# A change to a kernel

A Trainium2 kernel in Tile. Each change is traced through the code before it is run; then its result is given, and at the end why.

## The inputs

From the reference program:

~~~python
kernel_name = 'mk_conv_attn_hybrid_d4_conv_nchw128_47cbc8'
~~~

The reference program's inputs, by name, type and shape:

~~~text
x: float32 [8, 128, 16, 16]
L0_conv_W: float32 [128, 128, 3, 3]
L1_conv_ln_w: float32 [128]
L1_conv_ln_b: float32 [128]
L1_conv_in_proj_w: float32 [512, 128]
L1_conv_conv_w_f: float32 [256, 1, 4]
L1_conv_conv_b_f: float32 [256]
L1_conv_xproj_w_f: float32 [40, 256]
L1_conv_dtproj_w_f: float32 [256, 8]
L1_conv_dtproj_b_f: float32 [256]
L1_conv_A_log_f: float32 [256, 16]
L1_conv_D_f: float32 [256]
L1_conv_conv_w_b: float32 [256, 1, 4]
L1_conv_conv_b_b: float32 [256]
L1_conv_xproj_w_b: float32 [40, 256]
L1_conv_dtproj_w_b: float32 [256, 8]
L1_conv_dtproj_b_b: float32 [256]
L1_conv_A_log_b: float32 [256, 16]
L1_conv_D_b: float32 [256]
L1_conv_conv_w_s: float32 [256, 1, 4]
L1_conv_conv_b_s: float32 [256]
L1_conv_xproj_w_s: float32 [40, 256]
L1_conv_dtproj_w_s: float32 [256, 8]
L1_conv_dtproj_b_s: float32 [256]
L1_conv_A_log_s: float32 [256, 16]
L1_conv_D_s: float32 [256]
L1_conv_out_proj_w: float32 [128, 256]
L1_conv_fuse1_w: float32 [128, 256, 3, 3]
L1_conv_fuse1_b: float32 [128]
L1_conv_fuse2_w: float32 [128, 256, 3, 3]
L1_conv_fuse2_b: float32 [128]
L2_attn_Wq: float32 [128, 128]
L2_attn_Wk: float32 [128, 128]
L2_attn_Wv: float32 [128, 128]
L2_attn_qn_w: float32 [128]
L2_attn_qn_b: float32 [128]
L2_attn_kn_w: float32 [128]
L2_attn_kn_b: float32 [128]
L2_ffn_router_w: float32 [128, 8]
L2_ffn_router_b: float32 [8]
L2_ffn_expert_w: float32 [8, 128, 128]
L2_ffn_expert_b: float32 [8, 128]
L3_attn_tok_W: float32 [128, 128]
L3_attn_tok_b: float32 [128]
L3_attn_ln1_g: float32 [8, 128]
L3_attn_ln1_b: float32 [8, 128]
L3_attn_Wq: float32 [8, 128, 128]
L3_attn_bq: float32 [8, 128]
L3_attn_Wk: float32 [8, 128, 128]
L3_attn_bk: float32 [8, 128]
L3_attn_Wv: float32 [8, 128, 128]
L3_attn_bv: float32 [8, 128]
L3_attn_Wo: float32 [8, 128, 128]
L3_attn_bo: float32 [8, 128]
L3_attn_ln2_g: float32 [8, 128]
L3_attn_ln2_b: float32 [8, 128]
L3_attn_W1: float32 [8, 128, 512]
L3_attn_b1: float32 [8, 512]
L3_attn_W2: float32 [8, 512, 128]
L3_attn_b2: float32 [8, 128]
L3_attn_proj: float32 [8, 44, 16]
L3_attn_enc_lin_W: float32 [128, 10]
L3_attn_enc_lin_b: float32 [10]
L3_attn_dec_lin_W: float32 [10, 128]
L3_attn_dec_lin_b: float32 [128]
L3_ffn_sigma: float32 [16]
L3_ffn_phi: float32 [4096, 16]
L3_ffn_M_u: float32 [4, 3, 128, 128]
L3_ffn_M_phi_plus: float32 [4, 16, 128, 128]
L3_ffn_M_phi_minus: float32 [4, 16, 128, 128]
L3_ffn_log_weights: float32 [4]
L3_ffn_gumbel: float32 [4]
~~~

## The kernel

This version passes the check below. Parts that the changes do not touch are left out, as marked.

~~~python
import math
from contextlib import ExitStack
import numpy as np
import concourse.bacc as bacc
import concourse.bass as bass
import concourse.tile as tile
from concourse import bass_utils, mybir
F32 = mybir.dt.float32
AF = mybir.ActivationFunctionType
ALU = mybir.AluOpType
AX = mybir.AxisListType
PSUM = bass.MemoryType.PSUM
P = 128
B = 8
L = 256
NT = B * L
BLK = 512
NBLK = NT // BLK
DI = 256
NST = 16
DTR = 8
NPROJ = DTR + 2 * NST
BRANCHES = ("f", "b", "s")
NE = 8
NL = 8
NH = 8
DH = 16
M = 44
HM = NH * M
PAIR = 2 * M
NPAIR = NH // 2
PD = 2 * DH
DFF = 512
LAT = 10
KEPS = 1e-4
RATIO = M ** -0.5
NK = 16
FRACS = (1, 2, 4, 8)
TAPS = 3
LN_EXP = "natural_log_exp_and_others"
GELU = "gelu_and_others"
LW = {}
# ... lines 43 to 45 left out
LW_COLS = LW["f"].stop
# ... lines 47 to 50 left out
def _fixed_pos_emb(dim, n):
    inv = (1.0 / 10000.0 ** (np.arange(0, dim, 2, dtype=np.float32) / np.float32(dim))).astype(np.float32)
    s = np.arange(n, dtype=np.float32)[:, None] * inv[None, :]
    return np.concatenate([np.sin(s), np.cos(s)], axis=-1).astype(np.float32)
def _constants():
# ... lines 56 to 66 left out
    c["sin"] = np.tile(np.repeat(lpe[:, : DH // 2], 2, axis=-1).T, (NH, 1)) * np.where(p % 2, -1.0, 1.0).astype(np.float32)[:, None]
    c["cos"] = np.tile(np.repeat(lpe[:, DH // 2 :], 2, axis=-1).T, (NH, 1))
    c["more"] = np.isin(p % FG, MORE).astype(np.float32)[:, None]
    c["rev8"] = np.tile(np.arange(NE, 0, -1, dtype=np.float32), (P, 1))
    c["rev4"] = np.tile(np.arange(4, 0, -1, dtype=np.float32), (P, 1))
    return c
def _columns(parts):
    at, n = {}, 0
    for k, a in parts.items():
        at[k] = (n, n + a.shape[1])
        n += a.shape[1]
    return at
def _vectors(x):
    v = {}
    def col(name, a):
        a = np.asarray(a)
        v[name] = a.reshape(-1, P).T if a.size >= P else np.pad(a.reshape(-1, 1), ((0, P - a.size), (0, 0)))
# ... lines 84 to 102 left out
def _rows(x):
    r = {
        "router_b": x["L2_ffn_router_b"],
        "sigma": x["L3_ffn_sigma"],
        "logw": x["L3_ffn_log_weights"],
        "gumbel": x["L3_ffn_gumbel"],
    }
    return {k: np.asarray(a).reshape(1, -1) for k, a in r.items()}
def _conv_weight(w):
    return np.asarray(w).reshape(P, 2, P, 9).transpose(2, 1, 3, 0)
def _weights(x):
# ... lines 114 to 145 left out
    T = np.zeros((P, NK, 2, HL + 1), np.float32)
# ... lines 147 to 153 left out
class Env:
    def __init__(self, ctx, tc, dram, cols):
# ... lines 156 to 158 left out
        pool = ctx.enter_context(tc.tile_pool(name="shared", bufs=1))
        self.pool = pool
        self.cst = pool.tile([P, dram["cst"].shape[1]], F32, tag="cst", name="cst")
        self.vecs = pool.tile([P, dram["vecs"].shape[1]], F32, tag="vecs", name="vecs")
        self.rows = pool.tile([P, dram["rows"].shape[1]], F32, tag="rows", name="rows")
        self.mean = pool.tile([P, P], F32, tag="mean", name="mean")
        self.ones = pool.tile([P, P], F32, tag="ones", name="ones")
        self.eps = pool.tile([P, 1], F32, tag="eps", name="eps")
        self.sg = pool.tile([P, NK], F32, tag="sg", name="sg")
# ... lines 168 to 170 left out
        self.center = pool.tile([P, P], F32, tag="center", name="center")
        self.X = pool.tile([P, NT], F32, tag="X", name="X")
        self.early = ExitStack()
        early = self.early.enter_context(tc.tile_pool(name="early", bufs=1))
        self.w = {
            k: (pool if k in ("tok", "enc", "dec") else early).tile(
# ... lines 177 to 180 left out
        self.diag = early.tile([P, 3, 2, 5, P], F32, tag="diag", name="diag")
    def load_shared(self):
        nc = self.nc
        nc.scalar.dma_start(self.cst, self.dram["cst"])
        nc.scalar.dma_start(self.vecs, self.dram["vecs"])
        nc.scalar.dma_start(self.rows, self.dram["rows"].partition_broadcast(P))
    def load_weights(self):
        for k, t in self.w.items():
            self.nc.sync.dma_start(t, self.dram[k])
    def c(self, name):
        a, b = self.cols["cst"][name]
        return self.cst[:, a:b]
    def v(self, name, i=0):
        a, _ = self.cols["vecs"][name]
        return self.vecs[:, a + i : a + i + 1]
    def vs(self, name):
        a, b = self.cols["vecs"][name]
        return self.vecs[:, a:b]
    def r(self, name):
        a, b = self.cols["rows"][name]
        return self.rows[:, a:b]
    def ln_exp(self):
        self.tc.keep_in_program_order(self.nc.scalar.preload_act_table_set(LN_EXP))
    def mm(self, out, lhsT, rhs, start=True, stop=True):
        self.nc.tensor.matmul(out, lhsT=lhsT, rhs=rhs, start=start, stop=stop)
class Tables:
    def __init__(self, E):
        self.E = E
        self.at = len(E.nc.cur_bb.bb.instructions)
        self.last = None
    def use(self, name):
        ins = self.E.nc.scalar.preload_act_table_set(name).ins
        traced = self.E.nc.cur_bb.bb.instructions
        for i in traced[self.at :]:
            if i is ins or i.engine != ins.engine:
                continue
            self._order(ins, i)
            if self.last is not None:
                self._order(i, self.last)
        if self.last is not None:
            self._order(ins, self.last)
        self.at, self.last = len(traced), ins
    def _order(self, late, early):
        info = mybir.DependencyInfo(mybir.DependencyClass.NoSync, mybir.DependencyReason.DATA)
        self.E.tc.add_manual_dep(late, early.name, info, reason="tables")
def bc(ap, axis, n):
    a = ap.unsqueeze(axis)
    shape = list(a.shape)
    shape[axis] = n
    return a.to_broadcast(shape)
def blk(i):
    return slice(i * BLK, (i + 1) * BLK)
FG = 32
NG = P // FG
MAX_TAPS = (0, 2, 4, 6, 8)
MORE_TAPS = (7,)
MORE = tuple(r for r in range(FG) if r % 5 in (0, 2))
JOINED = (0, 2)
JOIN = tuple(r for r in range(FG) if r % 5 in (1, 3))
def adder_layer(E):
    nc, tc = E.nc, E.tc
    with ExitStack() as ctx:
        p = ctx.enter_context(tc.tile_pool(name="l0", bufs=1))
        accp = ctx.enter_context(tc.tile_pool(name="l0acc", bufs=3))
        absp = ctx.enter_context(tc.tile_pool(name="l0abs", bufs=4))
        po = ctx.enter_context(tc.tile_pool(name="l0po", bufs=2, space=PSUM))
        ps = ctx.enter_context(tc.tile_pool(name="l0ps", bufs=2, space=PSUM))
        x = p.tile([P, B, L], F32, tag="x", name="x0")
# ... lines 249 to 251 left out
        w = p.tile([P, 9, P], F32, tag="w", name="w0")
        nc.sync.dma_start(w, E.dram["adder"])
        E.load_weights()
        sel1 = p.tile([P, 2 * FG - 1], F32, tag="sel1", name="sel1")
        sel2 = p.tile([P, 2 * FG - 1], F32, tag="sel2", name="sel2")
# ... lines 257 to 259 left out
        neg = p.tile([P, 2, FG], F32, tag="neg", name="neg")
# ... lines 261 to 264 left out
        pad = p.tile([P, B, 18, 18], F32, tag="pad", name="pad0")
        nc.gpsimd.memset(pad, 0.0)
        s1 = p.tile([P, B], F32, tag="s1", name="s1")
        nc.vector.tensor_reduce(s1, x, AX.X, ALU.add)
        mu = ps.tile([P, B], F32, tag="st", name="mu0")
        E.mm(mu, E.c("group"), s1)
        xc = p.tile([P, B, L], F32, tag="xc", name="xc0")
        nc.vector.tensor_tensor(xc, x, bc(mu[:, :], 2, L), ALU.subtract)
        s2 = p.tile([P, B], F32, tag="s2", name="s2")
        for b in range(B):
            sq = accp.tile([P, L], F32, tag="sq", name="sq0")
            nc.scalar.activation(sq, xc[:, b, :], AF.Square, accum_out=s2[:, b : b + 1])
        var = ps.tile([P, B], F32, tag="st", name="var0")
        E.mm(var, E.c("group"), s2)
        rs = p.tile([P, B], F32, tag="rs", name="rs0")
        nc.scalar.activation(rs, var, AF.Sqrt, bias=E.eps)
# ... lines 281 to 288 left out
        for kw in range(3):
            t = p.tile([P, B, 18 * 16], F32, tag=f"sh{kw}", name=f"sh{kw}")
            nc.gpsimd.tensor_copy(t.rearrange("p b (h w) -> p b h w", w=16), pad[:, :, :, kw : kw + 16])
            shifted.append(t)
        nc.gpsimd.tensor_sub(E.center, E.c("ident"), E.mean)
        diagonals(E)
        def tap(k):
            kh, kw = divmod(k, 3)
            return shifted[kw][:, :, kh * 16 : kh * 16 + L]
        def add(out, lhsT, src, start, stop):
            for i in range(NBLK):
                E.mm(out[i * FG : (i + 1) * FG, :], lhsT, src[:, 2 * i : 2 * i + 2, :], start, stop)
        px = ps.tile([P, BLK], F32, tag="px", name="px0")
        for k in MAX_TAPS + MORE_TAPS:
            add(px, neg[:, int(k in MORE_TAPS), :], tap(k), k == MAX_TAPS[0], k == MORE_TAPS[-1])
        xsum = p.tile([P, BLK], F32, tag="xsum", name="xsum")
        nc.scalar.copy(xsum, px)
        wsum = []
        for taps in (MAX_TAPS, MORE_TAPS):
            pw = ps.tile([P, 1], F32, tag="st", name="wsum")
            for k in taps:
                E.mm(pw, w[:, k, :], E.ones[:, 0:1], start=k == taps[0], stop=k == taps[-1])
            sb = p.tile([P, 1], F32, tag=f"wsum{len(wsum)}", name="wsum_sb")
            nc.scalar.copy(sb, pw)
            wsum.append(sb)
        wall = p.tile([P, 1], F32, tag="wall", name="wall")
        nc.vector.scalar_tensor_tensor(wall, wsum[1], E.c("more"), wsum[0], ALU.mult, ALU.add)
        sums = p.tile([P, NG, BLK], F32, tag="sums", name="sums")
        total = p.tile([P, NBLK, BLK], F32, tag="total", name="total")
        for g in range(NG):
            out = po.tile([P, BLK], F32, tag="o", name="o")
            for r in range(FG):
# ... lines 321 to 323 left out
                for k in range(9):
# ... lines 325 to 328 left out
                    d = absp.tile([P, B, L], F32, tag="dv" if k in maxima else "da", name="d")
# ... lines 330 to 346 left out
UB = 2
UT = UB * L
NPAIRS = B // UB
CN = 2
NCH = NST // CN
SHARE = 2
LATER = None
def mamba_layer(E):
    tc = E.tc
    with ExitStack() as ctx:
        F = _Fuse(E, ctx)
        with ExitStack() as inner:
            _scans(E, inner, F)
        F.psum = ctx.enter_context(tc.tile_pool(name="l1fps", bufs=4, space=PSUM, reuse_waits="tile"))
# ... lines 361 to 372 left out
def diagonals(E):
    for k, s in enumerate(BRANCHES):
        for h in range(2):
            for j in range(4):
                E.nc.gpsimd.tensor_scalar_mul(E.diag[:, k, h, j, :], E.c("ident"), E.v("cw" + s, 4 * h + j))
            E.nc.gpsimd.tensor_scalar_mul(E.diag[:, k, h, 4, :], E.c("ident"), E.v("D" + s, h))
class _Chain:
    def __init__(self, steps):
        self.steps, self.cut, self.done = steps, False, False
# ... lines 382 to 394 left out
def _scans(E, ctx, F):
    nc, tc = E.nc, E.tc
    w_x, w_dt = E.w["xproj"], E.w["dtproj"]
    one = ctx.enter_context(tc.tile_pool(name="l1one", bufs=1, reuse_waits="tile"))
    two = ctx.enter_context(tc.tile_pool(name="l1two", bufs=2, reuse_waits="tile"))
    three = ctx.enter_context(tc.tile_pool(name="l1three", bufs=3, reuse_waits="tile"))
    scratch = ctx.enter_context(tc.tile_pool(name="l1dram", bufs=2, space=bass.MemoryType.DRAM))
    pda = ctx.enter_context(tc.tile_pool(name="l1pda", bufs=1, space=PSUM, reuse_waits="tile"))
    ps = ctx.enter_context(tc.tile_pool(name="l1ps", bufs=1, space=PSUM, reuse_waits="tile"))
    F.psum = ps
    ident = E.c("ident")
    xn, us = {}, {}
    neg_a = one.tile([P, 3, 2 * NST], F32, tag="neg_a", name="neg_a")
    das = [pda.tile([P, UB, L], F32, tag=f"da{j}", name=f"da{j}") for j in range(3)]
    E.ln_exp()
    def norm(p):
# ... lines 411 to 414 left out
        xc = one.tile([P, UT], F32, tag="ln_xc", name="ln_xc")
        nc.scalar.copy(xc, pxc)
        rstd = one.tile([P, UT], F32, tag="ln_rstd", name="ln_rstd")
# ... lines 418 to 422 left out
        nc.scalar.activation(rstd, var, AF.Ln, bias=E.eps)
        nc.scalar.activation(var, rstd, AF.Exp, scale=-0.5)
        yield LATER
        t = xn[p] = two.tile([P, UT], F32, tag="xn", name="xn1")
        nc.vector.tensor_mul(t, xc, var)
        nc.scalar.activation(t, t, AF.Identity, scale=E.v("ln_w"), bias=E.v("ln_b"))
        us[p] = two.tile([P, 2, UT], F32, tag="u", name="u1")
        yield from projected(p, 0, us[p])
    def projected(p, first, dst):
        for h in range(2):
            pu = F.bank([P, UT], "pu")
            E.mm(pu, E.w["in_proj"][:, first + h * P : first + (h + 1) * P], xn[p])
            yield 1
            yield LATER
            nc.scalar.copy(dst[:, h, :], pu)
    def gates(p):
        z = F.z[p] = F.two.tile([P, 2, UT], F32, tag="z", name="z")
        yield from projected(p, DI, z)
        for h, tag in enumerate(("ln_xc", "ln_rstd")):
            t = one.tile([P, UT], F32, tag=tag, name="sigz")
            yield LATER
            for _ in sigmoid(t, z[:, h]):
                pass
            yield LATER
            nc.gpsimd.tensor_mul(z[:, h], z[:, h], t)
# ... lines 448 to 461 left out
        for j, (m, o, src) in enumerate(taps):
# ... lines 463 to 466 left out
    def biased(s, h, pc, dst):
        dst = dst.rearrange("p (b l) -> p b l", l=L)
        if s == "b":
            pc = pc[:, :, ::-1]
        elif s == "s":
            dst, pc = dst.rearrange("p b (i q) -> p b q i", q=4), pc.rearrange("p b (q i) -> p b q i", q=4)
        nc.scalar.activation(dst, pc, AF.Identity, bias=E.v("cb" + s, h))
    def sigmoid(t, src):
        nc.scalar.activation(t, src, AF.Exp, scale=-1.0)
        yield LATER
        nc.scalar.activation(t, t, AF.Ln, bias=E.ones[:, 0:1])
        yield LATER
        nc.scalar.activation(t, t, AF.Exp, scale=-1.0)
    def projections(k, uc, proj, tag):
        pp = ps.tile([NPROJ, UT], F32, tag=tag, name="pp")
        for h in range(2):
            E.mm(pp, w_x[:, k, h, :], uc[:, h, :], start=h == 0, stop=h == 1)
        return pp
    def softplus(k, s, h, proj, d, e, r, tag, gen):
        pd = ps.tile([P, UT], F32, tag=tag, name="pd")
# ... lines 487 to 490 left out
        nc.scalar.activation(e, pd, AF.Abs, bias=db)
        nc.scalar.activation(d, pd, AF.Relu, bias=db)
        yield LATER
        nc.scalar.activation(e, e, AF.Exp, scale=-1.0)
        one_e = ps.tile([P, UT], F32, tag=tag, name="one_e")
        nc.scalar.activation(one_e, e, AF.Identity, bias=E.ones[:, 0:1])
# ... lines 497 to 501 left out
    def tiles():
        uc, delta, du = (two.tile([P, 2, UT], F32, tag=n, name=n) for n in ("uc", "delta", "du"))
        pre, sig = (one.tile([P, 2, UT], F32, tag=n, name=n) for n in ("pre", "sig"))
        proj = one.tile([NPROJ, UT], F32, tag="proj", name="proj")
        rows = scratch.tile([2 * NST, UT], F32, tag="rows", name="rows")
        return dict(uc=uc, delta=delta, du=du, rows=rows), pre, sig, proj
    def prepare(k, s, p, got):
        new, pre, sig, proj = tiles()
        uc, delta = new["uc"], new["delta"]
        for h in range(2):
            pc = ps.tile([P, UB, L], F32, tag="s", name="pconv")
# ... lines 513 to 528 left out
    def first_unit(k, s, p, got):
        src = E.X[:, blk(p)]
        pxc = ps.tile([P, UT], F32, tag="s", name="xc1")
        E.mm(pxc, E.center, src)
        rstd = one.tile([P, UT], F32, tag="ln_rstd", name="ln_rstd")
        nc.scalar.activation(rstd, pxc, AF.Square)
        var = ps.tile([P, UT], F32, tag="f", name="var1")
        E.mm(var, E.mean, rstd)
        nc.scalar.activation(rstd, var, AF.Ln, bias=E.eps)
        nc.scalar.activation(rstd, rstd, AF.Exp, scale=-0.5)
        t = xn[p] = two.tile([P, UT], F32, tag="xn", name="xn1")
        nc.vector.tensor_mul(t, pxc, rstd)
        nc.vector.tensor_scalar(t, t, E.v("ln_w"), E.v("ln_b"), ALU.mult, ALU.add)
        us[p] = two.tile([P, 2, UT], F32, tag="u", name="u1")
        tags = ("f", "s")
        for h in range(2):
            pu = ps.tile([P, UT], F32, tag=tags[h], name="pu")
# ... lines 546 to 554 left out
        for h in range(2):
            pc = ps.tile([P, UB, L], F32, tag=tags[h], name="pconv")
# ... lines 557 to 578 left out
    def chunk(name, at, c):
        if c < states // CN:
            i, j = divmod(c, NCH)
            t = two.tile([P, CN, UT], F32, tag=name, name=name)
            src = got[i]["rows"][at + j * CN : at + (j + 1) * CN, :]
            nc.sync.dma_start(t, src.partition_broadcast(P))
            got[i][name, j] = t
    def row(name, r):
        i, n = divmod(r, NST)
        c, j = divmod(n, CN)
        return got[i][name, c][:, j, :]
    def inputs(r, gen=nc.gpsimd):
        if r < states:
            dbs[r] = three.tile([P, 2, UT], F32, tag="db", name="dbu")
            gen.tensor_tensor(dbs[r], got[r // NST]["du"], bc(row("bs", r), 1, 2), ALU.mult)
    def rows_of_c(r):
        if r < states:
            pcs[r] = ps.tile([P, UT], F32, tag="cs", name="pcs")
            nc.scalar.copy(pcs[r], row("cs", r))
    def decays(g):
        r, h = divmod(g, 2)
        if r < states:
            i, n = divmod(r, NST)
            d = got[i]["delta"][:, h, :].rearrange("p (b l) -> p b l", l=L)
            a = neg_a[:, units[i][0], h * NST + n : h * NST + n + 1]
            nc.scalar.activation(das[g % 3][:, :, 1:], d[:, :, 1:], AF.Exp, scale=a)
# ... lines 605 to 618 left out
        def until(state):
            while r < state:
                yield LATER
# ... lines 622 to 649 left out
    for _ in range(2):
        more.advance()
    with tc.manual_schedule(engines={nc.tensor.engine, nc.vector.engine, nc.scalar.engine, nc.gpsimd.engine}):
        for r in range(states):
            i, n = divmod(r, NST)
            k, s, p = units[i]
            if r % (len(BRANCHES) * NST) == 0:
                F.y[p] = F.two.tile([P, 3, 2, UT], F32, tag="y", name="y")
# ... lines 658 to 664 left out
            st = two.tile([P, 2, UT], F32, tag="st", name="st")
# ... lines 666 to 670 left out
            if n == 0:
                if i:
                    result(i - 1, acc)
                acc = ps.tile([P, 2, UT], F32, tag="acc", name="acc")
                for h in range(2):
                    E.mm(acc[:, h, :], E.diag[:, k, h, 4, :], got[i]["uc"][:, h, :], start=True, stop=False)
            hc = three.tile([P, 2, UT], F32, tag="hc", name="hc")
# ... lines 678 to 689 left out
class _Fuse:
    def __init__(self, E, ctx):
        self.E = E
        nc, tc = E.nc, E.tc
        def enter(name, bufs):
            return ctx.enter_context(tc.tile_pool(name=name, bufs=bufs, side="right", reuse_waits="tile"))
        one = enter("l1fone", 1)
        self.two, self.four = enter("l1ftwo", 2), enter("l1ffour", 4)
        self.w = [one.tile([P, 2, 9, P], F32, tag=f"f{j}", name=f"f{j}") for j in range(2)]
        self.pads = [one.tile([P, 2, UB, 18, 18], F32, tag=f"pad{j}", name=f"pad{j}") for j in range(2)]
# ... lines 700 to 703 left out
    def load(self):
        tc = self.E.tc
        for t, name in zip(self.w, ("fuse1", "fuse2")):
            tc.keep_in_program_order(self.E.nc.sync.dma_start(t, self.E.dram[name]))
    def bank(self, shape, name):
        return self.psum.tile(shape, F32, tag="f", name=name)
    def copy(self, dst, src):
        if self.alone:
            self.E.nc.vector.tensor_copy(dst, src)
        else:
            self.E.nc.scalar.copy(dst, src)
# ... lines 715 to 732 left out
    def attention(self, p, b):
        E, nc, two, four = self.E, self.E.nc, self.two, self.four
        ident = E.c("ident")
# ... lines 736 to 738 left out
        for k in range(2):
# ... lines 740 to 745 left out
            sb = four.tile([P, 2, DI], F32, tag="t", name="tok")
# ... lines 747 to 755 left out
        mx = two.tile([P, 2], F32, tag="mx", name="mx")
        nc.vector.tensor_reduce(mx, pa, AX.X, ALU.max)
        nc.vector.tensor_scalar_mul(mx, mx, -1.0)
        at = four.tile([P, 2, DI], F32, tag="t", name="at")
        sm = two.tile([P, 2], F32, tag="sm", name="sm")
# ... lines 761 to 777 left out
        att = four.tile([P, 2, DI], F32, tag="t", name="att")
# ... lines 779 to 829 left out
class _Layer2:
    def __init__(self, S):
        nc = S.nc
        self.w = S.lw.tile([P, LW_COLS], F32, tag="w", name="lw2")[:, 0 : L2["b"].stop]
        nc.sync.dma_start(self.w, S.dram["layer2"])
        qk = self.w[:, 0 : 2 * P].rearrange("p (n d) -> p n d", d=P)
        m = S.small.tile([P, 2], F32, tag="wm", name="wm")
        nc.vector.tensor_reduce(m, qk, AX.X, ALU.add)
        nc.vector.tensor_scalar_mul(m, m, 1.0 / P)
        nc.vector.tensor_tensor(qk, qk, bc(m[:, :], 2, P), ALU.subtract)
    def __getitem__(self, k):
        return self.w[:, L2[k]]
def first_max(E, take, p, rev, name):
    nc = E.nc
    _, g, n = p.shape
    m = take(name + "m", [P, g])
    nc.vector.tensor_reduce(m, p, AX.X, ALU.max)
    hot = take(name + "h", [P, g, n])
    nc.vector.tensor_tensor(hot, p, bc(m, 2, n), ALU.is_equal)
    nc.vector.tensor_tensor(hot, hot, bc(rev, 1, g), ALU.mult)
    at = take(name + "a", [P, g])
    nc.vector.tensor_reduce(at, hot, AX.X, ALU.max)
    nc.vector.tensor_tensor(hot, bc(rev, 1, g), bc(at, 2, n), ALU.is_equal)
    return m, hot
def softmax_last(E, take, p, name):
    nc = E.nc
    _, g, n = p.shape
    m = take(name + "m", [P, g])
    nc.vector.tensor_reduce(m, p, AX.X, ALU.max)
    nc.vector.tensor_tensor(p, p, bc(m, 2, n), ALU.subtract)
    nc.scalar.activation(p, p, AF.Exp)
    nc.vector.tensor_reduce(m, p, AX.X, ALU.add)
    nc.vector.reciprocal(m, m)
    nc.vector.tensor_tensor(p, p, bc(m, 2, n), ALU.mult)
def _layer2(S, x):
    nc, two, many = S.nc, S.two, S.many
    ident = S.c("ident")
# ... lines 867 to 869 left out
    for u in us:
        xcs, rstds = [], []
        for n in ("q", "k"):
            xc = bank(S, [P, BLK], "xc2")
            S.mm(xc, w[n], u)
            sq = many.tile([P, BLK], F32, tag="t", name="lsq2")
# ... lines 876 to 886 left out
        for n, xc, rstd in zip(("q", "k"), xcs, rstds):
            d = two.tile([P, BLK], F32, tag="r" + n, name=n + "2")
# ... lines 889 to 891 left out
        v = two.tile([P, 4, P], F32, tag="vo", name="v2")
# ... lines 893 to 907 left out
    room = two.tile([P, HM], F32, tag="ex0", name="ex2")
    used = [0]
    def take(_, shape):
        a = used[0]
        used[0] += math.prod(shape[1:])
        t = room[:, a : used[0]]
        return t if len(shape) == 2 else t.rearrange("p (g n) -> p g n", n=shape[2])
# ... lines 915 to 923 left out
    m1, hot1 = first_max(S, take, p, rev, "t1")
    nc.vector.scalar_tensor_tensor(p, hot1, -2.0, p, ALU.mult, ALU.add)
    m2, hot2 = first_max(S, take, p, rev, "t2")
    s = take("s", [P, g])
# ... lines 928 to 930 left out
    nc.vector.tensor_mul(m2, m2, s)
    nc.vector.tensor_tensor(hot1, hot1, bc(m1, 2, NE), ALU.mult)
    nc.vector.tensor_tensor(hot2, hot2, bc(m2, 2, NE), ALU.mult)
    nc.vector.tensor_add(hot1, hot1, hot2)
    yield True
    half = NE // 2
    for j, (u, xj) in enumerate(zip(us, x)):
        y = many.tile([P, 4, P], F32, tag="t", name="y2")
        for c in range(4):
            for e0 in (0, half):
                pe = bank(S, [P, half, P], "pe2")
                S.mm(pe, u[:, c * P : (c + 1) * P], w["w"][:, e0 * P : (e0 + half) * P])
                for e in range(half):
# ... lines 944 to 946 left out
                    else:
                        nc.vector.scalar_tensor_tensor(y[:, c, :], pe[:, e, :], weight, y[:, c, :], ALU.mult, ALU.add)
            yield True
        pt = bank(S, [NE, 4, P], "pt2e")
        for c in range(4):
            nc.tensor.transpose(pt[:, c, :], hot1[:, 4 * j + c, :], ident)
        wt = many.tile([P, BLK], F32, tag="t", name="wt2")[0:NE]
        nc.scalar.copy(wt, pt.rearrange("e c n -> e (c n)"))
        po = bank(S, [P, BLK], "po2e")
        S.mm(po, w["b"][0:NE, :], wt, start=True, stop=False)
        for c in range(4):
            S.mm(po[:, c * P : (c + 1) * P], y[:, c, :], ident, start=False, stop=c == 3)
        nc.vector.tensor_add(xj, xj, po)
        yield True
def _image(S, q, k, v, X):
    nc, two, many = S.nc, S.two, S.many
    scale = 1.0 / math.sqrt(P)
    pa = bank(S, [P, 2, L], "pa2")
    for i in range(2):
        S.mm(pa[:, i, :], q[:, i * P : (i + 1) * P], k)
    mx = two.tile([P, 2], F32, tag="mx2", name="mx2")
    nc.vector.tensor_reduce(mx, pa, AX.X, ALU.max)
    nc.vector.tensor_scalar_mul(mx, mx, -scale)
    yield True
    at = two.tile([P, 2, L], F32, tag="ctx", name="at2")
    sm = two.tile([P, 2], F32, tag="sm2", name="sm2")
    for i in range(2):
        nc.scalar.activation(
            at[:, i, :], pa[:, i, :], AF.Exp, scale=scale, bias=mx[:, i : i + 1], accum_out=sm[:, i : i + 1]
        )
    nc.vector.reciprocal(sm, sm)
# ... lines 978 to 981 left out
    for j in range(2):
        for i in range(2):
            nc.tensor.transpose(pt[:, j, i * P : (i + 1) * P], at[:, i, j * P : (j + 1) * P], S.c("ident"))
    att = many.tile([P, 2, L], F32, tag="t", name="att2")
    nc.scalar.copy(att, pt)
# ... lines 987 to 992 left out
def performer_layer(E, W):
    nc, tc = E.nc, E.tc
    with ExitStack() as ctx:
        S = Env.__new__(Env)
        S.__dict__.update(E.__dict__)
        T0, T1 = (Env.__new__(Env) for _ in range(2))
        def enter(name, bufs, **kw):
            return ctx.enter_context(tc.tile_pool(name=name, bufs=bufs, reuse_waits="tile", **kw))
        def own(T, j):
            T.two = enter(f"ptwo{j}", 2)
            T.many = enter(f"pmany{j}", 5)
            T.psum = enter(f"pps{j}", 4, space=PSUM)
        own(T0, 0)
        S.small = one = enter("pone", 1)
        S.lw = enter("plw", 2)
        own(T1, 1)
        S.tables = Tables(E)
        S.H, S.spectral = W.H, W
        S.keps = one.tile([P, 1], F32, tag="keps", name="keps")
        nc.gpsimd.memset(S.keps, KEPS)
        S.lb = one.tile([P, NL], F32, tag="lb", name="lb")
        for i in range(NL):
            nc.gpsimd.tensor_scalar_mul(S.lb[:, i : i + 1], S.v(f"ln1_b{i}"), float(L))
        S.layers = {"2": _Layer2(S)}
        streams = []
        for j, T in enumerate((T0, T1)):
            T.__dict__.update({k: v for k, v in S.__dict__.items() if k not in T.__dict__})
            streams.append(_performer_stream(T, (2 * j, 2 * j + 1)))
        with tc.high_priority(offset=tc.cur_priority - E.mark):
            for _ in range(HALF_LAYER):
                next(streams[0])
        interleave(streams)
EXCHANGE = [i ^ 1 for i in range(32)]
HALF_LAYER = 16
def interleave(parts):
    while parts:
        parts = [p for p in parts if next(p, None)]
def bank(S, shape, name):
    return S.psum.tile(shape, F32, tag="b", name=name)
class _Layer:
    def __init__(self, S, i):
        nc = S.nc
        self.w = S.lw.tile([P, LW_COLS], F32, tag="w", name=f"lw{i}")
        nc.sync.dma_start(self.w, S.dram["layers"][i])
        pb = bank(S, [P, 1], "pb3")
        S.mm(pb, self["o"], S.v(f"bv{i}"))
        self.bo = S.lw.tile([P, 1], F32, tag="bo", name="bo3")
        nc.vector.tensor_add(self.bo, pb, S.v(f"bo{i}"))
    def __getitem__(self, k):
        return self.w[:, LW[k]]
def _layer(S, i):
    if i not in S.layers:
        S.layers[i] = _Layer(S, i)
    return S.layers[i]
def _norms(S, srcs, g=None, b=None, sums=None):
    nc = S.nc
    xcs, rstds, out = [], [], []
    for src in srcs:
        xc = bank(S, [P, BLK], "xc3")
        S.mm(xc, S.center, src)
        sq = S.many.tile([P, BLK], F32, tag="t", name="lsq3")
        nc.scalar.activation(sq, xc, AF.Square)
        xcs.append(xc)
        rstds.append(sq)
    yield True
    for sq in rstds:
        var = bank(S, [P, BLK], "var3")
        S.mm(var, S.mean, sq)
        nc.scalar.activation(sq, var, AF.Ln, bias=S.eps)
        nc.scalar.activation(sq, sq, AF.Exp, scale=-0.5)
    yield True
    for j, (xc, rstd) in enumerate(zip(xcs, rstds)):
        u = S.two.tile([P, BLK], F32, tag="u", name="u3")
        if sums is None:
            nc.vector.tensor_mul(u, xc, rstd)
        else:
            for q in range(2):
                cols = slice(q * L, (q + 1) * L)
                nc.vector.scalar_tensor_tensor(
                    u[:, cols], xc[:, cols], 1.0, rstd[:, cols], ALU.mult, ALU.mult, accum_out=sums[j][:, q : q + 1]
                )
        if g is not None:
            nc.vector.tensor_scalar(u, u, g, b, ALU.mult, ALU.add)
        out.append(u)
    yield True
    return out
def _performer_stream(S, blocks):
    nc, two = S.nc, S.two
# ... lines 1081 to 1085 left out
    for hj, u in zip(h, xn):
        ph = bank(S, [P, BLK], "ph")
        S.mm(ph, S.w["tok"], u)
        nc.vector.scalar_tensor_tensor(
            hj.rearrange("p (b l) -> p b l", l=L),
            ph.rearrange("p (b l) -> p b l", l=L),
            S.v("tok_b"),
            bc(S.c("pe"), 1, 2),
            ALU.add,
            ALU.add,
        )
        yield True
    for i in range(NL):
        w = _layer(S, i)
        sums = [two.tile([P, 2], F32, tag=f"us{j}", name="us3") for j in range(2)]
# ... lines 1101 to 1108 left out
        for u in us:
            g = two.tile([P, 4, BLK], F32, tag="g", name="g3")
            hidden.append(g)
            for f in range(4):
                p1 = bank(S, [P, BLK], "p1")
                S.mm(p1, w["w1"][:, f * P : (f + 1) * P], u)
                nc.scalar.activation(g[:, f, :], p1, AF.Gelu, bias=S.v(f"b1{i}", f))
                if f % 2:
                    yield True
        S.tables.use(LN_EXP)
        for hj, g in zip(h, hidden):
            p2 = bank(S, [P, BLK], "p2")
            for f in range(4):
                S.mm(p2, w["w2"][:, f * P : (f + 1) * P], g[:, f, :], start=f == 0, stop=f == 3)
            nc.vector.scalar_tensor_tensor(hj, p2, S.v(f"b2{i}"), hj, ALU.add, ALU.add)
            yield True
        if i == NL // 2 - 1:
            S.tables.use(GELU)
            zs = []
            for hj in h:
                pz = bank(S, [LAT, BLK], "pz3")
                S.mm(pz, S.w["enc"], hj)
                z = two.tile([LAT, BLK], F32, tag="z", name="z3")
                nc.scalar.activation(z, pz, AF.Gelu, bias=S.v("enc_b")[0:LAT, :])
                zs.append(z)
            S.tables.use(LN_EXP)
            yield True
# ... lines 1136 to 1141 left out
    for hj, xj in zip(h, x):
        th = S.two.tile([P, BLK], F32, tag="u", name="th")
# ... lines 1144 to 1151 left out
def _performer_attention(S, i, w, H, u, sums, j):
    nc, two, many = S.nc, S.two, S.many
    ident = S.c("ident")
    def rotated(name):
        pa = bank(S, [P, 2, L], "pa3")
        S.mm(pa.rearrange("p b l -> p (b l)"), w[name], u)
        bias = S.v(f"b{name}{i}")
        r = two.tile([P, 2, L], F32, tag="r" + name, name="r" + name)
        o = many.tile([P, 2, L], F32, tag="t", name="ro3")
        nc.vector.scalar_tensor_tensor(o, pa, bias, bc(S.c("sin"), 1, 2), ALU.add, ALU.mult)
        sq = many.tile([P, BLK], F32, tag="t", name="sq" + name)
        nc.scalar.activation(sq, pa.rearrange("p b l -> p (b l)"), AF.Square, bias=bias)
        nc.vector.scalar_tensor_tensor(r, pa, bias, bc(S.c("cos"), 1, 2), ALU.add, ALU.mult)
        o = o.rearrange("p b l -> p (b l)")
        nc.vector.stream_shuffle(o, o, EXCHANGE)
# ... lines 1167 to 1173 left out
    pl = bank(S, [P, P], "pl3")
    for n, sq in enumerate((sqk, sqq)):
        for c in range(4):
            S.mm(
                pl[c * 4 * NH : (c + 1) * 4 * NH, :],
                S.c("sel")[:, n * 4 * NH : (n + 1) * 4 * NH],
                sq[:, c * P : (c + 1) * P],
                start=n == 0,
                stop=n == 1,
            )
    dt = two.tile([P, P], F32, tag="dt", name="dt3")
    nc.scalar.copy(dt, pl)
    pl = bank(S, [P, 4, 4 * NH], "pl3")
    nc.tensor.transpose(pl.rearrange("p c n -> p (c n)"), dt, ident)
    dg = two.tile([P, 4, 2, NH], F32, tag="dg", name="dg3")
    nc.vector.tensor_copy(dg.rearrange("p c n h -> p c (n h)"), pl[:, :, 0 : 2 * NH])
    ub = two.tile([P, 2, PAIR], F32, tag="ub", name="ub3")
    nc.vector.tensor_scalar(sums, sums, S.v(f"ln1_g{i}"), S.lb[:, i : i + 1], ALU.mult, ALU.add)
    for b in range(2):
        nc.vector.tensor_scalar(ub[:, b, :], S.ones[:, 0:PAIR], sums[:, b : b + 1], KEPS, ALU.mult, ALU.mult)
    mx = two.tile([P, 4, NH], F32, tag="mxk", name="mxk")
    ek = two.tile([P, 4, HM], F32, tag="ek", name="ek3")
    for c in range(4):
        yield True
        pf = bank(S, [P, HM], "pf3")
        S.mm(pf, k[:, c * P : (c + 1) * P], w["f"])
        f = pf.rearrange("p (h m) -> p h m", m=M)
        nc.vector.tensor_reduce(mx[:, c, :], f, AX.X, ALU.max)
        e = ek[:, c, :]
        nc.vector.tensor_tensor(
            e.rearrange("p (h m) -> p h m", m=M), f, bc(mx[:, c, :], 2, M), ALU.subtract
        )
        nc.scalar.activation(e, e, AF.Exp, scale=0.5)
    yield True
    m2 = two.tile([P, 2, NH], F32, tag="m2", name="m2")
    mxv = mx.rearrange("p (b c) h -> p b c h", c=2)
    nc.vector.tensor_tensor(m2, mxv[:, :, 0, :], mxv[:, :, 1, :], ALU.max)
    nc.vector.tensor_sub(mx, mx, dg[:, :, 0, :])
    pm = bank(S, [2 * NH, P], "pm3")
    nc.tensor.transpose(pm, m2.rearrange("p b h -> p (b h)"), ident)
    gm = two.tile([2 * NH, 1], F32, tag="gm", name="gm")
    nc.vector.tensor_reduce(gm, pm, AX.X, ALU.max)
    dm = two.tile([2 * NH, 2 * NH], F32, tag="dm", name="dm")
    nc.vector.tensor_scalar_mul(dm, ident[0 : 2 * NH, 0 : 2 * NH], gm)
    pg = bank(S, [P, 2, NH], "pg3")
    S.mm(pg.rearrange("p b h -> p (b h)"), S.ones[0 : 2 * NH, :], dm)
    nc.vector.tensor_tensor(mxv, mxv, bc(pg[:, :, :], 2, 2), ALU.subtract)
    vo = two.tile([P, 4 * NPAIR, PD + 2], F32, tag="vo", name="vo")
    fac = vo[:, :, PD : PD + 2]
    nc.scalar.activation(fac, mx.rearrange("p c (n h) -> p (c n) h", h=2), AF.Exp, scale=0.5)
    pv = bank(S, [P, 4, NPAIR, PD], "pv3")
    wv = w["v"].rearrange("p (n d) -> p n d", d=PD + 2)
    for c in range(4):
        S.mm(pv[:, c, :, :], u[:, c * P : (c + 1) * P], wv[:, :, 0:PD])
    nc.vector.tensor_tensor(
        vo[:, :, 0:PD].rearrange("p n (h d) -> p n h d", d=DH),
        pv.rearrange("p c n (h d) -> p (c n) h d", d=DH),
        bc(fac, 3, DH),
        ALU.mult,
    )
    qp = two.tile([P, NPAIR, BLK], F32, tag="g", name="qp")[0:PAIR]
    def query(c):
        pf = bank(S, [P, HM], "pq3")
        S.mm(pf, q[:, c * P : (c + 1) * P], w["f"])
        f = pf.rearrange("p (h m) -> p h m", m=M)
        mq = two.tile([P, NH], F32, tag="mq", name="mq")
        nc.vector.tensor_reduce(mq, f, AX.X, ALU.max)
        nc.vector.tensor_tensor(mq, mq, dg[:, c, 1, :], ALU.add)
        ex = two.tile([P, HM], F32, tag=f"ex{j}", name="ex")
        nc.vector.tensor_tensor(ex.rearrange("p (h m) -> p h m", m=M), f, bc(mq[:, :], 2, M), ALU.subtract)
        nc.scalar.activation(ex, ex, AF.Exp, scale=0.5)
        return ex
    def turned(c, ex):
        px = bank(S, [PAIR, NPAIR, P], "px3")
        for n in range(NPAIR):
            nc.tensor.transpose(px[:, n, :], ex[:, n * PAIR : (n + 1) * PAIR], ident)
        nc.scalar.activation(qp[:, :, c * P : (c + 1) * P], px, AF.Identity, bias=S.keps[0:PAIR, :])
    ex = []
    for c in range(2):
        yield True
        ex.append(query(c))
    yield True
    pc = bank(S, [PAIR, 2, NPAIR, PD + 2], "pc3")
    for b in range(2):
        S.mm(pc[:, b, :, :], ub[:, b, :], wv, start=True, stop=False)
        for n in range(NPAIR):
            for c in (2 * b, 2 * b + 1):
                S.mm(
                    pc[:, b, n, :],
                    ek[:, c, n * PAIR : (n + 1) * PAIR],
                    vo[:, c * NPAIR + n, :],
                    start=False,
                    stop=n == NPAIR - 1 and c == 2 * b + 1,
                )
        if b == 0:
            yield True
    ctx = two.tile([PAIR, 2, 2 * NPAIR, PD], F32, tag="ctx", name="ctx")
    own = bc(S.c("mask")[0:PAIR, :], 1, 2 * NPAIR)
    pcv = pc.rearrange("p b n d -> p (b n) d")
    ks = two.tile([PAIR, 2 * NPAIR, 2], F32, tag="ks", name="ks3")
    nc.vector.tensor_scalar_add(ks, pcv[:, :, PD : PD + 2], KEPS * L)
    nc.vector.tensor_tensor(ctx[:, 0], own, pcv[:, :, 0:PD], ALU.mult)
    nc.vector.tensor_tensor(
        ctx[:, 1].rearrange("p n (h d) -> p n h d", d=DH),
        own.rearrange("p n (h d) -> p n h d", d=DH),
        bc(ks[:, :, :], 3, DH),
        ALU.mult,
    )
    for c in range(4):
        yield True
        turned(c, ex[c])
        if c + 2 < 4:
            ex.append(query(c + 2))
    yield True
    pn = [bank(S, [P, BLK], "pn3") for _ in range(2)]
    for g in (1, 0):
        for b in range(2):
            for n in range(NPAIR):
                S.mm(
                    pn[g][n * PD : (n + 1) * PD, b * L : (b + 1) * L],
                    ctx[:, g, b * NPAIR + n, :],
                    qp[:, n, b * L : (b + 1) * L],
                )
    rd = many.tile([P, BLK], F32, tag="t", name="rd")
    nc.scalar.activation(rd, pn[1], AF.Ln)
    nc.scalar.activation(rd, rd, AF.Exp, scale=-1.0)
    yield True
    nc.vector.tensor_mul(rd, pn[0], rd)
    po = bank(S, [P, BLK], "po3")
    S.mm(po, w["o"], rd)
    nc.vector.scalar_tensor_tensor(H, po, w.bo, H, ALU.add, ALU.add)
KG = 2
HL = L // 2
TW = 2 * HL + 2
class Spectral:
    def __init__(self, E, ctx):
        nc = E.nc
        pool = ctx.enter_context(E.tc.tile_pool(name="spw", bufs=1, side="right", reuse_waits="tile"))
        self.T = pool.tile([P, NK, TW], F32, tag="T", name="T")
        nc.sync.dma_start(self.T, E.dram["T"])
        self.H = pool.tile([P, NT], F32, tag="H", name="H")
        self.u = pool.tile([P, B, TAPS - 1 + L], F32, tag="u", name="u4")
        nc.gpsimd.memset(self.u[:, :, 0 : TAPS - 1], 0.0)
        nc.gpsimd.tensor_tensor(self.T, self.T, bc(E.sg[:, :], 2, TW), ALU.mult)
        soft = pool.tile([P, 1, 4], F32, tag="soft", name="soft")
        nc.vector.tensor_add(soft[:, 0, :], E.r("logw"), E.r("gumbel"))
        def take(name, shape):
            return pool.tile(shape, F32, tag=name, name=name)[:]
        softmax_last(E, take, soft, "ss_")
        _, hot = first_max(E, take, soft, E.c("rev4"), "sf")
# ... lines 1324 to 1326 left out
    def take(self, E, t, xn, pt, dst):
        v = xn.rearrange("p (b i q) -> p b i q", b=2, q=2)
        for b in range(2):
            for q in range(2):
                E.nc.tensor.transpose(pt[:, 2 * b + q, :], v[:, b, :, q], E.c("ident"))
        E.nc.vector.tensor_copy(dst, pt.rearrange("p n d -> p (n d)"))
        E.nc.gpsimd.tensor_copy(self.u[:, 2 * t : 2 * t + 2, TAPS - 1 :], xn.rearrange("p (b l) -> p b l", b=2))
    @staticmethod
    def load(E, pool, step):
        m = pool.tile([P, 4, KG, 2, P], F32, tag="m", name="m4")
        E.nc.sync.dma_start(m, E.dram["Mphi"][step])
        return m
    def running(self, E, ms):
        nc = E.nc
        nc.vector.tensor_scalar_mul(ms[0], ms[0], self.hot[:, 0:1])
        for i in range(1, 4):
            nc.vector.scalar_tensor_tensor(ms[i], ms[i], self.hot[:, i : i + 1], ms[i - 1], ALU.mult, ALU.add)
def spectral_layer(E, W, out):
    nc, tc = E.nc, E.tc
    with ExitStack() as ctx:
        def enter(name, bufs, **kw):
            return ctx.enter_context(tc.tile_pool(name=name, bufs=bufs, reuse_waits="tile", **kw))
        ugp = enter("sug", 2)
        two = enter("stwo", 2)
# ... lines 1351 to 1360 left out
        acc = [
            po.tile([P, b1 - b0, 2, (hi - lo) // 2], F32, tag=f"g{j}", name=f"g{j}")
            for j, (i, lo, hi, b0, b1) in enumerate(groups)
        ]
        def at(tile, offset, *dims):
            a = tile[:]
            return bass.AP(a.tensor, a.offset + offset, [list(a.ap[0]), *([s, n] for s, n in dims)])
        n_evac = 0
        for step in range(NK // KG):
            m = W.load(E, two, step)
            W.running(E, [m[:, i].rearrange("p k s e -> p (k s e)") for i in range(4)])
            me = two.tile([P, 2, 4, KG, P], F32, tag="me", name="me4")
            nc.vector.tensor_tensor(me[:, 0], m[:, :, :, 0, :], m[:, :, :, 1, :], ALU.add)
            nc.gpsimd.tensor_tensor(me[:, 1], m[:, :, :, 0, :], m[:, :, :, 1, :], ALU.subtract)
            ug = ugp.tile([P, KG, 2, B, 2, HL], F32, tag="ug", name="ug")
            for b in range(B):
                for q in range(2):
                    p4 = pu.tile([P, KG, 2, HL], F32, tag="u", name="p4")
# ... lines 1379 to 1386 left out
            for k in range(KG):
                for s in range(2):
                    for j, (i, lo, hi, b0, b1) in enumerate(groups):
                        E.mm(
                            acc[j],
# ... lines 1392 to 1396 left out
        mu = one.tile([P, 4, TAPS, P], F32, tag="mu", name="m_u")
        nc.sync.dma_start(mu, E.dram["Mu"].rearrange("i d t e -> d i t e"))
        W.running(E, [mu[:, i].rearrange("p t e -> p (t e)") for i in range(4)])
        X = E.X.rearrange("p (b l) -> p b l", l=L)
        for j, (i, lo, hi, b0, b1) in enumerate(groups):
# ... lines 1402 to 1404 left out
            fin = two.tile([P, b1 - b0, hi - lo], F32, tag="fin", name="fin")
            nc.vector.tensor_tensor(
                fin.rearrange("p b (i q) -> p b q i", q=2),
                X[:, b0:b1, lo:hi].rearrange("p b (i q) -> p b q i", q=2),
                acc[j],
                ALU.add,
            )
            nc.sync.dma_start(out[b0:b1, :, lo:hi].rearrange("b c s -> c b s"), fin)
def program(tc, dram, out, cols):
    with ExitStack() as ctx:
        E = Env(ctx, tc, dram, cols)
        adder_layer(E)
        mamba_layer(E)
        E.early.close()
        with ExitStack() as tail:
            W = Spectral(E, tail)
            performer_layer(E, W)
            spectral_layer(E, W, out)
def host_arrays(inputs):
    parts = {"cst": _constants(), "vecs": _vectors(inputs), "rows": _rows(inputs)}
    cols = {k: _columns(v) for k, v in parts.items()}
    arrays = _weights(inputs)
    for k, v in parts.items():
        arrays[k] = np.concatenate(list(v.values()), axis=1)
    arrays = {k: np.ascontiguousarray(a, dtype=a.dtype) for k, a in arrays.items()}
    return arrays, cols
def kernel(**inputs):
    arrays, cols = host_arrays(inputs)
    nc = bacc.Bacc("TRN2", target_bir_lowering=False, num_devices=1)
    dram = {
        k: nc.dram_tensor(f"in_{k}", a.shape, mybir.dt.from_np(a.dtype), kind="ExternalInput").ap()
        for k, a in arrays.items()
    }
    out = nc.dram_tensor("out_y", (B, P, L), F32, kind="ExternalOutput").ap()
    with tile.TileContext(nc) as tc:
        program(tc, dram, out, cols)
    r = bass_utils.run_bass_kernel_spmd(nc, [{f"in_{k}": a for k, a in arrays.items()}], core_ids=[0])
    return np.asarray(r.results[0]["out_y"]).reshape(B, P, 16, 16)
~~~

## The check

Each version is built for the chip and then run in the instruction-level simulator with its race detector on. The run must end, and the outputs must be finite and agree with the reference within bounds. A version can fail by a data race, a semaphore race, a deadlock, NaN or inf, wrong values, a read of memory that it has not written, or a refusal by the build. The simulator fills memory that was never written with NaN and refuses most reads of bytes that still belong to an earlier tile. Tile gives a tile its slot at its first write; tiles of one tag take their slots in the order in which the code first writes them, while other ready work may be reordered; a deadlock over slots is found when the kernel is built. The race detector takes semaphore waits and drains, with what follows from them, as order. Queue order serves between TensorE's matmuls and transposes, except in the row-tile case below; on another engine it does not order a compute instruction's write after an earlier compute instruction's read, whatever the distance. It also counts as data races, when nothing orders them, two engines on one PSUM bank and 32-partition quadrant, reads included; two matmuls from different row tiles of one tiling mode into one bank and quadrant; and two Pool instructions in which different Q7 cores both read or both write the same 16 partitions, the cores being counted from each operand's start partition. A wait on an engine's compute instruction covers its earlier compute instructions. Most reads of SBUF or PSUM bytes last written under another tensor's name are refused, padding included.

## Change 1, to the kernel above

~~~diff
--- before.py
+++ after.py
@@ -1192,19 +1192,22 @@
     for b in range(2):
         nc.vector.tensor_scalar(ub[:, b, :], S.ones[:, 0:PAIR], sums[:, b : b + 1], KEPS, ALU.mult, ALU.mult)
     mx = two.tile([P, 4, NH], F32, tag="mxk", name="mxk")
-    ek = two.tile([P, 4, HM], F32, tag="ek", name="ek3")
-    for c in range(4):
+    ek = two.tile([P, NPAIR, 4, PAIR], F32, tag="ek", name="ek3")
+    def features(src, name):
+        pf = [bank(S, [P, 4, PAIR], name) for _ in range(NPAIR)]
+        for c in range(4):
+            for n in range(NPAIR):
+                rows = slice(n * PD, (n + 1) * PD)
+                S.mm(pf[n][:, c, :], src[rows, c * P : (c + 1) * P], w["f"][rows, n * PAIR : (n + 1) * PAIR])
+        return [p.rearrange("p c (h m) -> p c h m", m=M) for p in pf]
+    yield True
+    for n, f in enumerate(features(k, "pf3")):
+        m = mx[:, :, 2 * n : 2 * n + 2]
+        nc.vector.tensor_reduce(m, f, AX.X, ALU.max)
+        e = ek[:, n]
+        nc.vector.tensor_tensor(e.rearrange("p c (h m) -> p c h m", m=M), f, bc(m, 3, M), ALU.subtract)
+        nc.scalar.activation(e, e, AF.Exp, scale=0.5)
         yield True
-        pf = bank(S, [P, HM], "pf3")
-        S.mm(pf, k[:, c * P : (c + 1) * P], w["f"])
-        f = pf.rearrange("p (h m) -> p h m", m=M)
-        nc.vector.tensor_reduce(mx[:, c, :], f, AX.X, ALU.max)
-        e = ek[:, c, :]
-        nc.vector.tensor_tensor(
-            e.rearrange("p (h m) -> p h m", m=M), f, bc(mx[:, c, :], 2, M), ALU.subtract
-        )
-        nc.scalar.activation(e, e, AF.Exp, scale=0.5)
-    yield True
     m2 = two.tile([P, 2, NH], F32, tag="m2", name="m2")
     mxv = mx.rearrange("p (b c) h -> p b c h", c=2)
     nc.vector.tensor_tensor(m2, mxv[:, :, 0, :], mxv[:, :, 1, :], ALU.max)
@@ -1232,26 +1235,19 @@
         ALU.mult,
     )
     qp = two.tile([P, NPAIR, BLK], F32, tag="g", name="qp")[0:PAIR]
-    def query(c):
-        pf = bank(S, [P, HM], "pq3")
-        S.mm(pf, q[:, c * P : (c + 1) * P], w["f"])
-        f = pf.rearrange("p (h m) -> p h m", m=M)
-        mq = two.tile([P, NH], F32, tag="mq", name="mq")
+    def query(n, f):
+        mq = two.tile([P, 4, 2], F32, tag="mq", name="mq")
         nc.vector.tensor_reduce(mq, f, AX.X, ALU.max)
-        nc.vector.tensor_tensor(mq, mq, dg[:, c, 1, :], ALU.add)
-        ex = two.tile([P, HM], F32, tag=f"ex{j}", name="ex")
-        nc.vector.tensor_tensor(ex.rearrange("p (h m) -> p h m", m=M), f, bc(mq[:, :], 2, M), ALU.subtract)
+        nc.vector.tensor_tensor(mq, mq, dg[:, :, 1, 2 * n : 2 * n + 2], ALU.add)
+        ex = two.tile([P, 4, PAIR], F32, tag=f"ex{j}", name="ex")
+        nc.vector.tensor_tensor(ex.rearrange("p c (h m) -> p c h m", m=M), f, bc(mq[:, :, :], 3, M), ALU.subtract)
         nc.scalar.activation(ex, ex, AF.Exp, scale=0.5)
         return ex
-    def turned(c, ex):
-        px = bank(S, [PAIR, NPAIR, P], "px3")
-        for n in range(NPAIR):
-            nc.tensor.transpose(px[:, n, :], ex[:, n * PAIR : (n + 1) * PAIR], ident)
-        nc.scalar.activation(qp[:, :, c * P : (c + 1) * P], px, AF.Identity, bias=S.keps[0:PAIR, :])
-    ex = []
-    for c in range(2):
-        yield True
-        ex.append(query(c))
+    def turned(n, ex):
+        px = bank(S, [PAIR, BLK], "px3")
+        for c in range(4):
+            nc.tensor.transpose(px[:, c * P : (c + 1) * P], ex[:, c, :], ident)
+        nc.scalar.activation(qp[:, n, :], px, AF.Identity, bias=S.keps[0:PAIR, :])
     yield True
     pc = bank(S, [PAIR, 2, NPAIR, PD + 2], "pc3")
     for b in range(2):
@@ -1260,7 +1256,7 @@
             for c in (2 * b, 2 * b + 1):
                 S.mm(
                     pc[:, b, n, :],
-                    ek[:, c, n * PAIR : (n + 1) * PAIR],
+                    ek[:, n, c, :],
                     vo[:, c * NPAIR + n, :],
                     start=False,
                     stop=n == NPAIR - 1 and c == 2 * b + 1,
@@ -1279,11 +1275,15 @@
         bc(ks[:, :, :], 3, DH),
         ALU.mult,
     )
-    for c in range(4):
+    yield True
+    pf = features(q, "pq3")
+    ex = []
+    for n in range(NPAIR + 1):
+        if n < NPAIR:
+            ex.append(query(n, pf[n]))
         yield True
-        turned(c, ex[c])
-        if c + 2 < 4:
-            ex.append(query(c + 2))
+        if n:
+            turned(n - 1, ex[n - 1])
     yield True
     pn = [bank(S, [P, BLK], "pn3") for _ in range(2)]
     for g in (1, 0):
~~~

### Trace

1. Hunks in order.
- Hunk 1, k side: `ek` becomes `[P, NPAIR, 4, PAIR]`. A helper `features` takes four PSUM tiles of tag "b" and runs 16 matmuls with K = 32. The loop over `c` becomes a loop over pairs `n`. `mx` is written in head slices.
- Hunk 2, q side: `query(n, f)` takes a ready bank, and `mq` and `ex` are reshaped. `turned(n, ex)` transposes four chunks of one pair into `[PAIR, BLK]`. The two early queries go away.
- Hunk 3: the `pc` matmuls read `ek[:, n, c, :]`.
- Hunk 4: after `ctx`, `features(q, ...)` runs, then a loop of five trips with query one ahead of turned.

2. Sizes. `ek` is 4*4*88 = 1408 floats against 4*352 = 1408 before. `ex` is 4*88 = 352, equal to HM, so tag `ex0` keeps the size shared with `room`. `mq` is 4*2 = 8 against NH = 8. Each `pf` is 4*88*4 = 1408 bytes, inside one 2 KiB bank. `px` is 512 floats, exactly one bank. SBUF does not grow.

3. Contraction. Previously `f = k.T @ w["f"]` ran over all 128 rows. Now columns 88n..88n+87 use rows 32n..32n+31 only. Is anything outside those rows lost? `c["sin"]` is tiled `(NH, 1)` over DH rows, so row p belongs to head p // 16, and pair n holds heads 2n and 2n+1, rows 32n to 32n+31. Columns split as `"p (h m) -> p h m"`, so head 2n begins at 88n. A per-head feature map over joined heads must be zero off its 16 by 44 blocks. The fill of `w["f"]` is in left-out lines of `_weights`. The printed layouts (`PD = 2 * DH`, `ctx` and `pn` at `n * PD`) all use the same pairing, and per-head features do not mix heads. The dropped terms are zeros on that reading.

4. Operand legality of `S.mm(pf[n][:, c, :], src[rows, c*P:(c+1)*P], w["f"][rows, ...])`. For n = 3, rows are 96..127 in both operands; K = 32, M = 128, N = 88. The Trainium skill's TensorE page, in its tiling part, allows tile positions at 0/32/64/96, taken from where the operands start. The output starts at partition 0 with 128 partitions. `src` is the same `k` or `q` that was sliced in two dimensions before. Legal.

5. Row tiles and banks. Could two row tiles write one bank? Order of issue: c=0: n=0,1,2,3 into pf[0], pf[1], pf[2], pf[3]; c=1 the same; and so on. Row tile n touches only `pf[n]`, and each tile of tag "b" has a bank of its own. Between two matmuls, the PSUM page of the Trainium skill names a collision only for different row tiles in one bank and quadrant. Within `pf[n]`, the four writes come from one row tile, where queue order serves. So no pair inside `features` conflicts.

6. Flags. Each matmul has start and stop true. The second, at columns 88..175 of the bank, clears written-bits for the whole bank but no data, and none of the four is accumulated onto later. All 352 columns are written before the reduce.

7. A bank's previous occupant. Suppose `pf[2]` takes the slot of an earlier full-row result such as `pl`. That result was read by ScalarE or VectorE, which had waited for its matmul, and the first write into the new tile waits for that reader. This gives order by semaphore rather than by queue order across row tiles. The reverse also holds: `px` for pair 0 enters a slot freed by `query(0)`, whose reduce and subtract waited for the row-tile matmuls of that tile. The other banks are separate.

8. Slots on the k side. `T.psum` has bufs=4 per stream and `features` wants four at once. Is any "b" tile still held? Before it, the first `pl` is consumed by `nc.scalar.copy(dt, pl)`, the second by the copy to `dg`, and the `pa` tiles by the visible vector and scalar reads in `rotated` (its tail is left out, but it returns SBUF results that the matmuls use). Each reader depends only on work before it. First writes are in order 0,1,2,3. Later `pm`, `pg` and `pv` need one slot each, freed by the subtracts of the pairs.

9. Slots on the q side. `pc` is read by `ks` and by `ctx[:, 0]`, both before `features(q)`; neither needs a later bank, so its slot is released. Trips: n=0: query(0) reads pf[0]. n=1: query(1), then turned(0) takes the slot of pf[0]. n=2: query(2), then turned(1) takes a slot freed by pf[1] or px. n=3: query(3), turned(2). n=4: turned(3) only. At every px at least one pf has been fully read. After the loop two `pn` tiles fit, since all pf are dead.

10. `ex` has two slots per tag. ex[2] is first written in trip 2, after turned(0) in trip 1 read ex[0]. ex[3] follows turned(1) in trip 2. `mq` is read only within its query. No wait runs backward in code order. How the two attentions of a stream are driven is in left-out lines of `_performer_stream`. Even if they alternated, the reads that release pf tiles need no later bank: `mx`/`ek` and `mq`/`ex` are all SBUF, and ex slots are released by transposes into px, whose slots come from those already read tiles. No cycle follows from the printed lines.

11. Shapes of VectorE operands. f is `[128, 4, 2, 44]`; reducing X gives `[128, 4, 2]`, equal to `mx[:, :, 2n:2n+2]` and to `mq`. `bc(m, 3, M)` unsqueezes to `[128, 4, 2, 1]` and broadcasts to 44: three free dimensions, the count used by `vo[...]` with `bc(fac, 3, DH)`. `dg[:, :, 1, 2n:2n+2]` is `[128, 4, 2]`. Each subtract has one PSUM input, f; the other is SBUF. That keeps the limit of one PSUM tensor input.

12. Coverage. `mx` slices 0:2, 2:4, 4:6, 6:8 fill all eight heads before `m2` reads them; `ek[:, n]` fills all four pairs before `pc`. In `pc`, `ek[:, n, c, :]` is chunk c, pair n, equal to the old `ek[:, c, n*88:...]`. `ub`, `vo` and the start/stop flags are unchanged.

13. `turned`: for pair n, `ex[:, c, :]` is 128 by 88, transposed into `px[:, c*128:(c+1)*128]`; the activation writes `qp[:, n, :]`, 88 by 512. `pn` reads `qp[:, n, b*L:(b+1)*L]` after turned(3). All bytes are written, at the same places as before.

14. Generator steps. The k part yields 1+4 = 5, as before 4+1. The rest: old 2+1+1+4+1+1 = 10; new 1+1+1+5+1+1 = 10. `features` has no `yield`, so it is a plain function, and every yield is True as `interleave` needs. `HALF_LAYER = 16` meets no shortage.

15. Weighing. The riskiest new access is the set of 32-row matmuls, against bank sharing and the four-slot limit. It closes on `pf = [bank(S, [P, 4, PAIR], name) for _ in range(NPAIR)]` with row tile n going only to `pf[n]`, and on the queries reading each bank before `turned` asks for one. What remains is the unseen fill of `w["f"]` and the driver of the attentions. The forecast is a pass.

Verdict before the run: it passes the check (chance of passing: 86 in 100).

### Result

The version deadlocked.

~~~text
DeadlockException: Deadlock detected!
Tile lw2_13974 (needed by I-13975, InstDMACopy from kernel.py::1036) is waiting for a slot of tag 'w' of pool 'plw' (bufs=2); all of that tag's slots are held by lw0_11931, lw1_12948.
Tile ex_12456 (needed by I-12457, InstTensorTensor from kernel.py::1243) is waiting for a slot of tag 'ex0' of pool 'ptwo0' (bufs=2); all of that tag's slots are held by ex_12399, ex_12435.
Tile px3_12447 (needed by I-12448, InstMatmult from kernel.py::1249) is waiting for a slot of tag 'b' of pool 'pps0' (bufs=4); all of that tag's slots are held by pq3_12378, pq3_12379, pq3_12404, pq3_12405.
Tile mq_12480 (needed by I-12481, InstTensorReduce from kernel.py::1240) is waiting for a slot of tag 'mq' (without tag= or offset=, a tile's tag is its name) of pool 'ptwo0' (bufs=2); all of that tag's slots are held by mq_12453, mq_12465.
Tile ex_12468 (needed by I-12469, InstTensorTensor from kernel.py::1243) is waiting for a slot of tag 'ex1' of pool 'ptwo0' (bufs=2); all of that tag's slots are held by ex_12425, ex_12441.
Tile pq3_12896 (needed by I-12900, InstMatmult from kernel.py::205) is waiting for a slot of tag 'b' of pool 'pps1' (bufs=4); all of that tag's slots are held by pc3_12835, pc3_12845, pv3_12801, pv3_12822.
If the tiles on a line above must be live at the same time, raise bufs= for their tag or give some of them another tag.
  line 1439, in kernel: with tile.TileContext(nc) as tc:
~~~

## Trying a fix

Step 10's claim about alternating attentions fails. The tile numbers show two attentions in lockstep in ptwo0 and pps0. Each asks for four pq3 banks, but pps0 has four. After both finish queries 0 and 1, the freed banks hold the other attention's pq3 tiles: pq3_12378, 12379, 12404 and 12405 remain. Reading those needs ex_12456 (ex0) and ex_12468 (ex1); both tags are full until turned(0) transposes into px3_12447, which needs a bank. mq_12480 waits behind mq_12453 and mq_12465. The pps1 and lw2_13974 lines are likely downstream. Change 1's four banks taken before two-slot ex set this off. Every query must read its bank without waiting for px. ek, dead after pc and of exactly four ex sizes, supplies this without extra SBUF; the k side already does.

~~~diff
--- before.py
+++ after.py
@@ -1240,5 +1240,5 @@
         nc.vector.tensor_reduce(mq, f, AX.X, ALU.max)
         nc.vector.tensor_tensor(mq, mq, dg[:, :, 1, 2 * n : 2 * n + 2], ALU.add)
-        ex = two.tile([P, 4, PAIR], F32, tag=f"ex{j}", name="ex")
+        ex = ek[:, n]
         nc.vector.tensor_tensor(ex.rearrange("p c (h m) -> p c h m", m=M), f, bc(mq[:, :, :], 3, M), ALU.subtract)
         nc.scalar.activation(ex, ex, AF.Exp, scale=0.5)
~~~

Each query overwrites `ek[:, n]` once the pc matmuls have read it, so no subtract waits for a transpose. pq3 banks then drain through two mq slots, and px3_12447 gets one. SBUF use cannot grow; shapes match the k side. The risks are ek's longer life into the next layer, whose writes come later anyway, and a numerical or row-tile fault in the 32-row matmuls that the build failure hid. The unseen weight fill weighs most. Chance of passing: 85 in 100.

The patched version passed the check.

The pass confirms that the slot ring is gone and exposed no second fault in the 32-row matmuls; nothing was run on a chip. The patch cures the fault and keeps the change. Subtracts now wait for pc's reads, and ek stays live until the last transpose. "the freed banks hold the other attention's pq3 tiles" fits two; pq3_12378 and pq3_12379 are the first attention's own. px3_12447 would release only the `ex0` slot; `ex1` waits for the second attention's own `turned(0)`, whose `px` is requested later still. "Every query must" is too strong: originally `turned(0)` released query 2's slot.

## Why change 1 failed

The rule that decides the case comes from the check's text: tiles of one tag are first written in code order. The `yield True` between `query` and `turned` puts the second attention's four banks ahead of the first attention's first `px`, so a bank that is read goes to the other attention. Originally each query asked for one bank just before reading it, and its `ex` slot was free or released by an earlier `turned`.

On a chip. The build stops while the instructions are being ordered, so no program exists and nothing reaches a chip.

The trace in hindsight. Step 9 ran the q side for one attention alone: "At every px at least one pf has been fully read". A bank already read is not a free bank, since the other attention's `pf` tiles stand before that `px` in the tag's order. Step 10 raised alternation and closed it with "whose slots come from those already read tiles", never placing the second set of four tiles in the sequence. Its statement that "the reads that release pf tiles need no later bank" is false on the q side: query 2 needs an `ex` slot that `turned(0)` releases, and `turned(0)` needs a `px` bank requested after that query's own bank. Its "No wait runs backward in code order" is false too: px3_12447 waits for banks that only the third and fourth queries, later in the code, read. Step 7's claim that `px` enters a slot freed by `query(0)` falls with it, as does the second closing reason in step 15, that the queries read each bank before `turned` asks for one. The first, row tile n going only to `pf[n]`, stands.

The driver is left out, but `tag=f"ex{j}"` in a pool shared by both values of `j`, the yields inside `_performer_attention` and `enter(f"pps{j}", 4, space=PSUM)` pointed to two attentions against four banks. Writing out both up to the yield before `turned(0)` gives eight `pq3` requests ahead of the first `px3`. Step 8's k side has no such ring: its readers write `mx` and `ek` and need no further bank. The patched version gives the q side the same property by writing into `ek`. Step 14's yield counts agree before and after but do not bear on slots.

To carry over. When a change makes an interleaved generator request several slots of a shared tag at once, list that tag's requests across both generators in code order, yield by yield. Then check, for each request, that enough earlier holders can be read and released without it. A holder whose reader needs a slot requested later is harmless only while enough other holders clear for that request to be reached.
